# A change to a kernel

A Trainium2 kernel in raw Bass. Each change is traced through the code before it is run; then its result is given, and at the end why.

## The inputs

From the reference program:

~~~python
kernel_name = 'mk_pixart_seq_d4_seqx_r4_d05e4d'
~~~

The reference program's inputs, by name, type and shape:

~~~text
x: float32 [2, 1024, 256]
ctx_1024: float32 [2, 64, 256]
cond_1024: float32 [2, 256]
L0_xcond_Wq: float32 [256, 256]
L0_xcond_bq: float32 [256]
L0_xcond_Wkv: float32 [256, 512]
L0_xcond_bkv: float32 [512]
L0_xcond_Wp: float32 [256, 256]
L0_xcond_bp: float32 [256]
L0_xcond_Wss_q: float32 [256, 512]
L0_xcond_bss_q: float32 [512]
L0_xcond_Wss_kv: float32 [256, 512]
L0_xcond_bss_kv: float32 [512]
L1_xcond_ln_gamma: float32 [256]
L1_xcond_ln_beta: float32 [256]
L1_xcond_Wq: float32 [256, 256]
L1_xcond_Wk: float32 [256, 256]
L1_xcond_Wv: float32 [256, 256]
L1_xcond_router_W: float32 [768, 3]
L1_xcond_router_b: float32 [3]
L1_xcond_e_w1: float32 [3, 768, 512]
L1_xcond_e_b1: float32 [3, 512]
L1_xcond_e_w2: float32 [3, 512, 256]
L1_xcond_e_b2: float32 [3, 256]
L1_xcond_gate_w1: float32 [768, 256]
L1_xcond_gate_b1: float32 [256]
L1_xcond_gate_w2: float32 [256, 256]
L1_xcond_gate_b2: float32 [256]
L1_xcond_out_w: float32 [256, 256]
L1_xcond_out_b: float32 [256]
L2_xcond_W_mod: float32 [256, 1536]
L2_xcond_b_mod: float32 [1536]
L2_xcond_W_qkv: float32 [256, 768]
L2_xcond_b_qkv: float32 [768]
L2_xcond_W_proj: float32 [256, 256]
L2_xcond_b_proj: float32 [256]
L2_xcond_W_qc: float32 [256, 256]
L2_xcond_b_qc: float32 [256]
L2_xcond_W_kvc: float32 [256, 512]
L2_xcond_b_kvc: float32 [512]
L2_xcond_W_cproj: float32 [256, 256]
L2_xcond_b_cproj: float32 [256]
L2_xcond_W_mlp1: float32 [256, 1024]
L2_xcond_b_mlp1: float32 [1024]
L2_xcond_W_mlp2: float32 [1024, 256]
L2_xcond_b_mlp2: float32 [256]
L3_xcond_w_ada: float32 [256, 2304]
L3_xcond_b_ada: float32 [2304]
L3_xcond_w_qkv: float32 [256, 768]
L3_xcond_b_qkv: float32 [768]
L3_xcond_w_so: float32 [256, 256]
L3_xcond_b_so: float32 [256]
L3_xcond_w_q: float32 [256, 256]
L3_xcond_b_q: float32 [256]
L3_xcond_w_kv: float32 [256, 512]
L3_xcond_b_kv: float32 [512]
L3_xcond_w_co: float32 [256, 256]
L3_xcond_b_co: float32 [256]
L3_xcond_w_m1: float32 [256, 2048]
L3_xcond_b_m1: float32 [2048]
L3_xcond_w_m2: float32 [1024, 256]
L3_xcond_b_m2: float32 [256]
~~~

## The kernel

This version passes the check below. Parts that the changes do not touch are left out, as marked.

~~~python
from contextlib import ExitStack
import numpy as np
import concourse.bass as bass
import concourse.mybir as mybir
F32 = mybir.dt.float32
F32R = mybir.dt.float32r
ALU = mybir.AluOpType
ACT = mybir.ActivationFunctionType
X = mybir.AxisListType.X
P = 128
D = 256
KC = D // P
B = 2
L = 1024
T = L // P
NB = 2
TB = T // NB
BLK = TB * P
H = 16
HD = D // H
HC = P // HD
S = 64
SHIFT = 64
E = 3
RH = 512
MC = E * RH // P
HID = 1024
NC_HID = HID // P
TOPK = 16
VS = HD + 1
QK_SCALE = float(HD) ** -0.5
L1_SCALE = float(D) ** -0.5
EPS5, EPS6 = 1e-5, 1e-6
LOWEST = -3.4028234663852886e38
M_SC_Q, M_SH_Q, M_SC_KV, M_SH_KV = 0, 2, 4, 6
M_SH_A, M_SC_A, M_G_A, M_SH_M, M_SC_M, M_G_M = 8, 10, 12, 14, 16, 18
M3_SH_SA, M3_SC_SA, M3_G_SA, M3_SH_CA, M3_SC_CA, M3_G_CA, M3_SH_ML, M3_SC_ML, M3_G_ML = range(20, 38, 2)
N_MOD = 38
M_BG = 38
GATED = (M_G_A, M_G_M, M3_G_SA, M3_G_CA, M3_G_ML)
SCALES = (M_SC_Q, M_SC_KV, M_SC_A, M_SC_M, M3_SC_SA, M3_SC_CA, M3_SC_ML)
M_HB = 48
N_MC = 62
C_BQ0, C_BP0, C_BK0, C_GAMMA, C_BETA, C_GB2, C_OUTB = range(62, 76, 2)
C_BQ2, C_BK2, C_BQC, C_BKC, C_BCP, C_BM1 = 76, 78, 80, 82, 84, 86
C_BQ3, C_BK3, C_BQ3C, C_BK3C, C_BM13 = 94, 96, 98, 100, 102
C_COND, C_B2 = 118, 122
N_COL = 128
N_LN, N_Q, N_RES = 8, 3, 8
N_HT = 2 * N_LN + 2
NP = H // 2
N_RING = 2 + H * T + NP
N_KEY = 4 * T * NP + 2 * NP
KA = 3 * HD + 2
N_SPR = 12 * 16
N_FIRST = N_SPR + 2 * 16
# ... lines 57 to 63 stand in the diff
N_POOL3 = 5
N_DVE3 = NB * NC_HID - N_POOL3
YT_ORDER = {1: 0, 4: 1, 7: 2}
N_ROW = 8
R_G_A, R_G_SA, R_G_CA, R_BP0, R_B_A, R_BCP, R_B_SA, R_B_CA = range(N_ROW)
def turns_before(m):
    return sum(2 * T * p + T * half + 9 < m for p in range(NP) for half in range(2))
TAIL = UNITS - LEAD
TAIL_KEY = 2 * TAIL + turns_before(UNITS)
def key_entries(p, half):
    return 2 * max(0, 2 * T * p + T * half + 10 - LEAD) + 2 * p + half + 1
def key_bank(n):
    k = n - TAIL_KEY
    spare = [4 + (TAIL_KEY + i + 2) % 3 for i in range(3)] + [1, 3]
    return 4 + (n + 2) % 3 if k < 0 else spare[k % 5]
def bursts_of(n):
    u = n % (2 * T)
    if n < 4 or u == 4:
        return ()
    return {5: (n - 5,), 6: (n - 5,), 7: (n - 5, n - 4)}.get(u, (n - 4,))
def bursts_at_end(n):
    first = (NP - 1) * T
    return {2 * first + 2: (first - 1,), 2 * first + 4: (), 2 * first + 6: (first, first + 1)}.get(n, (n // 2 - 2,))
def build(nc, out, g):
    es = ExitStack()
    with es:
        base = (nc.sbuf_base + 63) // 64 * 64
        top = [base]
        def at(name, shape, dt, offset):
            return nc.alloc_sbuf_tensor_at(name, shape, dt, offset=offset)
        def keep(name, shape, dt=F32):
            size = int(np.prod(shape[1:])) * 4
            o = top[0]
            top[0] = o + (size + 31) // 32 * 32
            return at(name, shape, dt, o)
        def region(size):
            o = top[0]
# ... lines 101 to 140 left out
        mxT = keep("mxT", [2 * T, 2, P], F32R)
        filler = keep("filler", [P, BLK], F32R)
        row_of = keep("row_of", [P, B * N_ROW], F32R)
        row_hl = keep("row_hl", [P, D], F32R)
# ... lines 145 to 147 left out
        RA = region(40 * 1024 + 64)
# ... lines 149 to 221 left out
        qx = at("qx", [P, 4, L], F32R, RA)
# ... lines 223 to 247 left out
        ps = es.enter_context(nc.psum_tensor("ps", [P, 8, 512], F32))
# ... lines 249 to 271 left out
        ot_turned, passed = sem("ot_turned"), sem("passed")
        fill_ld, spread_ld, mrow_ld = sem("fill_ld"), [sem(f"spread_ld{i}") for i in range(3)], [sem("mrow_ld0"), sem("mrow_ld1")]
# ... lines 274 to 280 left out
        v_done, v_ready, v2_clear = sem("v_done"), sem("v_ready"), sem("v2_clear")
        ring_ready, ring_read, hi_ready, lo_ready, full_done, full_ready = (sem(n) for n in (
            "ring_ready", "ring_read", "hi_ready", "lo_ready", "full_done", "full_ready"))
        st_ready, st_read, pv2_done, acc_read, mt_ready = (sem(n) for n in (
            "st_ready", "st_read", "pv2_done", "acc_read", "mt_ready"))
# ... lines 286 to 289 left out
        gates_spread, gates_ready, gates_in = sem("gates_spread"), sem("gates_ready"), sem("gates_in")
# ... lines 291 to 316 left out
        def load_constants(eng):
            for tile, name in ((parity, "c_parity"), (head_mask, "c_head_mask"), (ones_ctx, "c_ones_ctx")):
                eng.dma_start(tile[:, :], g[name]).then_inc(consts_ld, 16)
            for i, name in enumerate(("L0_xcond_bkv", "L2_xcond_b_kvc", "L3_xcond_b_kv")):
                eng.dma_start(s_vb[:, i, :], g[name][D:2 * D].unsqueeze(0).broadcast_to([P, D])).then_inc(consts_ld, 16)
            for tile, name, a, z in ((vb2, "L2_xcond_b_qkv", 2 * D, 3 * D), (vb3, "L3_xcond_b_qkv", 2 * D, 3 * D),
                                     (rb, "L1_xcond_router_b", 0, E)):
                eng.dma_start(tile[:, :], g[name][a:z].unsqueeze(0).broadcast_to([P, z - a])).then_inc(consts_ld, 16)
# ... lines 325 to 331 left out
        def _(sp):
# ... lines 333 to 336 left out
                xb, o = g["x"][b, :, :], TB * ((2 * b + k) % 3)
                if k == 0:
                    sp.dma_start(x[:, o:o + TB, :], xb[SHIFT:SHIFT + BLK, :].rearrange("(t p) d -> p t d", p=P)).then_inc(x_ld[b][0], 16)
                else:
                    sp.dma_start(x[:, o:o + TB - 1, :], xb[SHIFT + BLK:L - SHIFT, :].rearrange("(t p) d -> p t d", p=P)).then_inc(x_ld[b][1], 16)
                    sp.dma_start(x[0:SHIFT, o + TB - 1, :], xb[L - SHIFT:L, :]).then_inc(x_ld[b][1], 16)
                    sp.dma_start(x[SHIFT:P, o + TB - 1, :], xb[0:SHIFT, :]).then_inc(x_ld[b][1], 16)
            load_x(0, 0)
            load_x(0, 1)
            for e in range(E):
                sp.dma_start(s_an[:, e, :, :], rows(g["L1_xcond_e_w1"][e, 2 * D:3 * D, :])).then_inc(s_an_ld, 16)
            sp.dma_start(s_gan[:, :, :], rows(g["L1_xcond_gate_w1"][2 * D:3 * D, :])).then_inc(s_an_ld, 16)
            sp.dma_start(s_ran[:, :, :], rows(g["L1_xcond_router_W"][2 * D:3 * D, :])).then_inc(s_an_ld, 16)
            for e in range(E):
                sp.dma_start(s_ev[:, e, :, :], rows(g["L1_xcond_e_w1"][e, D:2 * D, :])).then_inc(s_ev_ld, 16)
            sp.dma_start(s_gev[:, :, :], rows(g["L1_xcond_gate_w1"][D:2 * D, :])).then_inc(s_ev_ld, 16)
            sp.dma_start(s_rev[:, :, :], rows(g["L1_xcond_router_W"][D:2 * D, :])).then_inc(s_ev_ld, 16)
            def load_ra():
                for tile, name in ((wq0, "L0_xcond_Wq"), (wp0, "L0_xcond_Wp")):
                    sp.dma_start(tile[:, :, :], rows(g[name])).then_inc(wq_ld, 16)
                for tile, name in ((wg2, "L1_xcond_gate_w2"), (wout, "L1_xcond_out_w")):
                    sp.dma_start(tile[:, :, :], rows(g[name])).then_inc(ra_ld, 16)
                sp.dma_start(wqk2[:, :, :], rows(g["L2_xcond_W_qkv"][:, 0:2 * D])).then_inc(ra_ld, 16)
                sp.dma_start(wv2[:, :, :], rows(g["L2_xcond_W_qkv"][:, 2 * D:3 * D])).then_inc(ra_ld, 16)
                for e in range(E):
                    sp.dma_start(w1[:, e, :, :], rows(g["L1_xcond_e_w1"][e, 0:D, :])).then_inc(ra_ld, 16)
                sp.dma_start(wg1[:, :, :], rows(g["L1_xcond_gate_w1"][0:D, :])).then_inc(ra_ld, 16)
                sp.dma_start(w2[:, :, :], g["L1_xcond_e_w2"].rearrange("e (k p) n -> p (e k) n", p=P)).then_inc(ra_ld, 16)
            load_ra()
            load_x(1, 0)
            sp.wait_ge(set_act, 7)
            sp.dma_start(vw2[S:2 * S, 0, :], vw2[0:S, 0, :]).then_inc(ev_doubled, 16)
            sp.dma_start(vw2[0:S, 1, :], vw2[S:2 * S, 1, :]).then_inc(ev_doubled, 16)
            for b in range(B):
                sp.wait_ge(w2_done, b * 2 * MC + 2 * MC)
                sp.wait_ge(re_done, b * 2 * E + 2 * E)
                for tile, name in ((wproj, "L2_xcond_W_proj"), (wqc, "L2_xcond_W_qc"), (wcp, "L2_xcond_W_cproj"),
# ... lines 374 to 379 stand in the diff
                sp.dma_start(w3b[:, :, :], rows(g["L3_xcond_w_m2"])).then_inc(rc2_ld, 16)
                if b + 1 < B:
                    sp.wait_ge(w32_done, b * NB * NC_HID + NC_HID)
                    load_ra()
                ob, o0, o1 = out[b, :, :], TB * (2 * b % 3), TB * ((2 * b + 1) % 3)
                sp.wait_ge(x_final, b * NB + 1)
                sp.dma_start(ob[SHIFT:SHIFT + BLK, :].rearrange("(t p) d -> p t d", p=P), x[:, o0:o0 + TB, :]).then_inc(out_stored[0], 16)
                if b + 1 < B:
                    sp.wait_ge(out_stored[0], b * 16 + 16)
                    load_x(b + 1, 1)
                sp.wait_ge(x_final, b * NB + 2)
                sp.dma_start(ob[SHIFT + BLK:L - SHIFT, :].rearrange("(t p) d -> p t d", p=P), x[:, o1:o1 + TB - 1, :]).then_inc(out_stored[1], 16)
                sp.dma_start(ob[L - SHIFT:L, :], x[0:SHIFT, o1 + TB - 1, :]).then_inc(out_stored[1], 16)
                sp.dma_start(ob[0:SHIFT, :], x[SHIFT:P, o1 + TB - 1, :]).then_inc(out_stored[1], 16)
            sp.wait_ge(out_stored[0], B * 16)
            sp.wait_ge(out_stored[1], B * 48)
        @block.tensor
        def _(pe):
            def linear(bank, w, m, src, each=None):
                for c in range(KC):
                    if each is not None:
                        pe.wait_ge(each[0], each[1] + c + 1)
                    ins = pe.matmul(ps[:, bank, :], w[:, c, m * P:(m + 1) * P], src[:, c, :],
                                    start=c == 0, stop=c == KC - 1)
                return ins
            pe.wait_ge(ident_ld, 16)
            pe.wait_ge(set_dve, 1)
            for v in range(3):
                for c in range(KC):
                    ins = pe.transpose(ps[:, 1 + v, c * P:(c + 1) * P], s_xh[:, v, c * P:(c + 1) * P], ident[:, :])
            ins.then_inc(set_pe, 1)
            pe.wait_ge(s_q_ld, 16)
            for i in range(KC):
                for j in range(KC):
                    ins = pe.transpose(ps[:, 6, (j * KC + i) * P:(j * KC + i + 1) * P], s_q1[:, i, j * P:(j + 1) * P], ident[:, :])
            ins.then_inc(set_pe, 1)
            pe.wait_ge(rows_ld[0], 12 * 16)
# ... lines 417 to 506 left out
            for b in range(B):
# ... lines 508 to 533 left out
                def projection(row, k, w, src, bank, sources):
                    column = row_of[:, N_ROW * b + row:N_ROW * b + row + 1].broadcast_to([P, P])
                    for j in range(TB // 2):
                        if j == 0 and sources[0] is not None:
                            pe.wait_ge(*sources[0])
                        pe.matmul(ps[:, bank + j, :], column, row_hl[:, :].unsqueeze(1).broadcast_to([P, 2, D]), start=True, stop=False)
# ... lines 540 to 661 left out
                def turn_evidence(k):
                    pe.wait_ge(p1_ready, b * NB + k + 1)
                    pe.sem_inc(passed, 1)
# ... lines 665 to 684 left out
                def turn_logits(k):
# ... lines 686 to 688 left out
                    pe.sem_inc(passed, 1)
# ... lines 690 to 810 left out
                pe.wait_ge(v_ready, b * 3 + 1)
                linear(2, wqk2, KC, hT[:, 0]).then_inc(full_done, 1)
                def full_step(j, cols=slice(0, BLK)):
                    qk, k, c = j // 2 % 2, j // 4, j % 2
                    ins = pe.matmul(ps[:, (7, 6, 7, 6)[j // 2], cols], wqk2[:, c, (qk * KC + 1) * P:(qk * KC + 2) * P], hT[:, k, c, cols],
                                    start=c == 0 and cols.start == 0, stop=c == KC - 1 and cols.stop == BLK)
                    if c == KC - 1 and cols.stop == BLK:
                        ins.then_inc(full_done, 1)
                full_step(0)
                full_step(1)
                ln(2, 1)
                full_step(2)
# ... lines 823 to 830 left out
                def take_key():
                    n = keys[0]
                    keys[0] += 1
                    if n < TAIL_KEY + 3:
                        if n >= 3:
                            pe.wait_ge(st_read, b * N_KEY + n - 2)
                    elif n < TAIL_KEY + 5:
                        pe.wait_ge(ring_read, b * N_RING + uses[0])
                    else:
                        pe.wait_ge(st_read, b * N_KEY + n - 4)
                    return key_bank(n)
                def query_scores(p, u):
                    bank = take()
                    if p == 0:
                        for e in range(2):
                            r, t, half = slice(64 * e, 64 * e + 3 * HD), u // T * TB + u % TB, u % T // TB
                            ins = pe.matmul(ps[:, bank + e, :], qx[r, 0, t * P:(t + 1) * P], kx[r, 0, half * 512:(half + 1) * 512],
                                            start=True, stop=True)
                    else:
                        e, t = 1 - u % 2, u // 2
                        r = slice(64 * e, 64 * e + 3 * HD)
                        for half in range(2):
                            ins = pe.matmul(ps[:, bank + half, :], qx[r, p % 4, t * P:(t + 1) * P], kx[r, p % 4, half * 512:(half + 1) * 512],
                                            start=True, stop=True)
                    ins.then_inc(ring_ready, 1)
                def turn_maxima(p, half):
                    bank = take_key()
                    pe.wait_ge(mt_ready, b * 2 * NP + 2 * p + half + 1)
                    pe.transpose(ps[0:2 * T, bank, 0:P], mhl[:, p % 2, half, :, :, :].rearrange("p e i t -> p (e i t)").bitcast(F32), ident[:, :]).then_inc(st_ready, 1)
                def key_scores(p, u, i):
                    half, e, kc = u // T, u % 2, 2 * (u % T // 2) + i
# ... lines 862 to 864 left out
                    pe.matmul(ps[:, bank, :], kx[r, p % 4, kc * P:(kc + 1) * P], qx[r, p % 4, half * 512:(half + 1) * 512],
                              start=True, stop=True).then_inc(st_ready, 1)
                def weigh_values(w, i):
                    p, half, kc = w // T, w % T // TB, 2 * (w % TB) + i
                    pe.wait_ge(st_read, b * N_KEY + entry_of[2 * w + 1])
                    if w == 2 and i == 0:
                        pe.wait_ge(v_ready, b * 3 + 3)
                    if kc == 0 and half == 0 and p >= 1:
                        pe.wait_ge(acc_read, b * NP + p)
                    for e in range(2):
                        weights = pt[:, (2 * w + e) % 8, i * BLK:(i + 1) * BLK].rearrange("p (j a c) -> p j a c", a=2, c=P)
                        for part in range(2):
                            o = 32 * (2 * e + part)
                            ins = pe.matmul(ps[o:o + 32, 7, half * 2 * P:(half + 1) * 2 * P], v2[:, kc, VS * (2 * p + e):VS * (2 * p + e) + 32],
                                            weights[:, :, part, :], start=kc == 0 and half == 0, stop=kc == T - 1 and half == 1)
                    if i == 1:
                        ins.then_inc(pv2_done, 1)
                def finish(p):
                    bank = take()
                    pe.wait_ge(acc_read, b * NP + p + 1)
                    for j in range(TB):
                        ins = pe.transpose(ps[:, bank, j * P:(j + 1) * P], accS[:, p % 2, j * P:(j + 1) * P], ident[:, :])
                    ins.then_inc(ring_ready, 1)
                linear(take() + 1, wqk2, KC, hT[:, 1], (hT_ready, b * 2 * N_HT + 10)).then_inc(ring_ready, 1)
                linear(take() + 1, wqk2, 0, hT[:, 1]).then_inc(ring_ready, 1)
                full_step(3)
                values(1, (0,))
                pe.wait_ge(v2_clear, b + 1)
                first = N_SPR // 2
                loads = {1: 3 * b * N_SPR + N_SPR, 2: 2 * b * N_SPR + N_SPR, 3: b * (first + 2 * N_SPR) + first + N_SPR, 4: 3 * b * N_SPR + 2 * N_SPR,
                         5: 2 * b * N_SPR + 2 * N_SPR, 6: b * (first + 2 * N_SPR) + first + 2 * N_SPR, 7: 3 * b * N_SPR + 3 * N_SPR}
                for n in range(-LEAD, TAIL):
                    (p, u), m = divmod(n, 2 * T), n + LEAD
                    q, at_m = divmod(m, 2 * T)
                    if n >= 0:
                        if n == 0:
                            pe.wait_ge(gates_ready, b + 1)
                        elif n == 1:
                            pe.wait_ge(full_ready, b * 4 + 4)
                        elif n == 6 * T:
                            pe.wait_ge(fill_ld, b * N_FILL + N_FILL)
                        if u % T == 0:
                            pe.wait_ge(mrow_ld[u // T], (b * NP + p + 1) * N_MROW)
                        key_scores(p, u, 0)
                    if m == 0:
                        pe.wait_ge(first_ld, b * N_FIRST + N_FIRST)
                    elif m == TB:
                        pe.wait_ge(fill_ld, b * N_FILL + N_SPR // 2)
                    elif m == T:
                        pe.wait_ge(spread_ld[0], b * (first + 2 * N_SPR) + first)
                    elif m == 9:
                        pe.wait_ge(full_ready, b * 4 + 2)
                        turn_maxima(0, 0)
                    elif at_m == 0:
                        pe.wait_ge(spread_ld[q % 3], loads[q])
                    query_scores(q, at_m)
                    left, right = slice(0, 2 * P), slice(2 * P, BLK)
                    if m < 6:
# ... lines 923 to 953 stand in the diff
                    if at_m == 9 and 1 <= q < NP:
                        turn_maxima(q, 0)
                    elif at_m == 1 and 1 <= q <= NP:
                        turn_maxima(q - 1, 1)
                    if u == 13 and p >= 1:
                        finish(p - 1)
                for n in range(TAIL, UNITS, 2):
                    p, u = divmod(n, 2 * T)
                    if u % T == 0:
                        pe.wait_ge(mrow_ld[u // T], (b * NP + p + 1) * N_MROW)
                    for i in range(2):
                        for j in range(2):
                            key_scores(p, u + j, i)
                    for w in bursts_at_end(n):
                        for i in range(2):
                            weigh_values(w, i)
                    if n == TAIL:
                        turn_maxima(NP - 1, 1)
                    if u == 12:
                        finish(p - 1)
                for w in (UNITS // 2 - 2, UNITS // 2 - 1):
                    for i in range(2):
                        weigh_values(w, i)
                finish(NP - 1)
                assert uses == [N_RING] and keys == [N_KEY]
                for k in range(NB):
                    pe.wait_ge(ring_read, b * N_RING + N_RING)
                    for c in range(KC):
                        for t in range(TB):
                            ins = pe.transpose(ps[:, 4 * k + c, t * P:(t + 1) * P], xhat[:, TB * k + t, c * P:(c + 1) * P], ident[:, :])
                        ins.then_inc(ot_turned, 1)
                pe.wait_ge(rc1_ld, b * 9 * 16 + 9 * 16)
                pe.wait_ge(gates_in, b * 3 + 3)
                h0 = b * 2 * N_HT + 12
                projection(R_B_A, 0, wproj, hT, 2, (None, (hT_ready, h0 + 1), (hT_ready, h0 + 2)))
                projection(R_B_A, 1, wproj, hT, 6, (None, (hT_ready, h0 + 3), (hT_ready, h0 + 4)))
                context_attention(1, 3, 8, wqc, 3, wcp)
# ... lines 991 to 1065 left out
                def window_scores(u):
# ... lines 1067 to 1074 left out
                    for odd in range(2):
# ... lines 1076 to 1078 left out
                        for r in range(4):
                            rows = slice(32 * r, 32 * r + 32)
                            ins = pe.matmul(ps[:, 4 + r, odd * P:(odd + 1) * P], minus_max[rows, c, odd * S:odd * S + 1].broadcast_to([32, P]), maxW[rows, k, o:o + P], start=False, stop=True)
# ... lines 1082 to 1152 left out
                def top_turn(t):
# ... lines 1154 to 1156 left out
                    for half in range(2):
                        if half and t:
                            pe.wait_ge(to_ready, t0 + t)
                        for j in range(4):
                            ins = pe.transpose(ps[:, 2 + half, j * P:(j + 1) * P], prob3[:, (t + 2) % 3, (4 * half + j) * P:(4 * half + j + 1) * P], ident[:, :])
# ... lines 1162 to 1289 left out
        def _(act):
# ... lines 1291 to 1311 left out
            for bb in range(B):
                for c in range(KC):
                    col = C_COND + bb * KC + c
                    ins = act.activation(s_crep[:, c, bb, :], colT[:, col:col + 1].broadcast_to([P, P]), ACT.Copy)
# ... lines 1316 to 1334 left out
            for b in range(B):
# ... lines 1336 to 1441 left out
                def high_part(qk, k, bank):
                    col = (C_BQ2, C_BK2)[qk]
                    affine(dense[2 * qk][:, k * BLK:(k + 1) * BLK], ps[:, bank, :], 1.0, colT[:, col:col + 1]).then_inc(hi_ready, 1)
                for qk in range(2):
                    act.wait_ge(full_done, b * 6 + qk + 1)
                    high_part(qk, 0, 2 * qk)
                ln(2, 1, (mod, M_SC_A, M_SH_A))
                def next_key():
                    n = keys[0]
                    keys[0] += 1
                    act.wait_ge(st_ready, b * N_KEY + n + 1)
                    return key_bank(n)
                def maximum_rows(half):
                    act.activation(mxT[:, half, :], ps[0:2 * T, next_key(), 0:P], ACT.Copy).then_inc(st_read, 1)
                def probabilities(n, i):
                    bank = next_key()
                    if n % 2 == 0 and i == 0 and n >= 8:
                        act.wait_ge(pv2_done, b * T * NP + n // 2 - 3)
                    act.activation(pt[:, n % 8, i * 512:(i + 1) * 512], ps[:, bank, :], ACT.Exp, scale=QK_SCALE).then_inc(st_read, 1)
                def outputs(p):
                    act.wait_ge(pv2_done, b * T * NP + T * p + T)
                    if p >= 2:
                        act.wait_ge(ring_ready, u0 + turned[p - 2])
                    act.activation(accS[:, p % 2, :], ps[:, 7, :], ACT.Copy).then_inc(acc_read, 1)
                def full_part(qk, k, bank):
                    col = (C_BQ2, C_BK2)[qk] + 1
                    affine(full[qk][:, k, :], ps[:, bank, :], 1.0, colT[:, col:col + 1]).then_inc(full_ready, 1)
                act.wait_ge(ring_ready, u0 + 1)
                high_part(1, 1, 1)
                act.wait_ge(ring_ready, u0 + 2)
                high_part(0, 1, 3)
                act.wait_ge(full_done, b * 6 + 4)
                full_part(0, 0, 7)
                full_part(1, 0, 6)
                act.wait_ge(v_done, b * NB + NB)
                act.wait_ge(v2_clear, b + 1)
                for j in range(2):
# ... lines 1479 to 1488 stand in the diff
                scored = 2
                for n in range(-LEAD, UNITS):
                    (p, u), m = divmod(n, 2 * T), n + LEAD
                    q, at_m = divmod(m, 2 * T)
                    if m < UNITS:
                        scored += 1
                    if 0 <= n < TAIL:
                        probabilities(n, 0)
                        probabilities(n, 1)
                    elif n >= TAIL and n % 2:
                        for i in range(2):
                            for unit in (n - 1, n):
                                probabilities(unit, i)
                    if at_m == 9 and 1 <= q < NP:
                        maximum_rows(0)
                    elif at_m == 1 and 1 <= q <= NP:
                        maximum_rows(1)
                    if u == 3 and p >= 1:
                        outputs(p - 1)
                    if u == 13 and p >= 1:
                        scored += 1
                        turned[p - 1] = scored
                outputs(NP - 1)
                for k in range(NB):
                    for c in range(KC):
                        act.wait_ge(ot_turned, b * NB * KC + k * KC + c + 1)
                        act.activation(hT[:, k, c, :], ps[:, 4 * k + c, :], ACT.Copy).then_inc(hT_ready, 1)
                context_attention(1, 3, None, C_BQC, 4, (mod, M_SC_M, M_SH_M))
                n0 = b * NB * NC_HID
                def mlp_out(done, k, scale, bias):
                    act.wait_ge(done, n0 + k * NC_HID + NC_HID)
                    residual(k, 4 + 2 * k, scale, bias)
                for n in range(NB * NC_HID):
                    act.wait_ge(h2_done, n0 + n + 1)
                    if n >= 4:
                        act.wait_ge(w22_done, n0 + n - 3)
                    m = n % NC_HID
# ... lines 1526 to 1576 left out
                def turned(t):
                    for half in range(2):
                        act.wait_ge(tp_turned, 2 * t0 + 2 * t + half + 1)
                        if t >= 2:
                            act.wait_ge(tpv_done, t0 + t - 1)
                        act.activation(probT[:, t % 2, 4 * half:4 * half + 4, :], ps[:, 2 + half, :].rearrange("p (j q) -> p j q", q=P), ACT.Copy).then_inc(tpT_ready, 1)
# ... lines 1583 to 1665 left out
        def _(dve):
# ... lines 1667 to 1681 left out
            dve.memset(row_hl[64:, :].bitcast(F32), 0.0)
# ... lines 1683 to 1714 left out
            dve.tensor_copy(filler[:, :].rearrange("p (a q) -> p a q", q=P), ident[:, :].unsqueeze(1).broadcast_to([P, TB, P]))
            dve.tensor_tensor(row_of[:, :], ident[:, 0:B * N_ROW], ident[:, 32:32 + B * N_ROW], ALU.add).then_inc(set_dve, 1)
# ... lines 1717 to 1732 left out
            def pair_keys(b, i):
                for c in range(KC):
                    ins = dve.tensor_tensor(kpair[:, c, :, :], kT2[:, i, c, b, :].unsqueeze(1).broadcast_to([P, 2, S]),
                                            parity[:, :].unsqueeze(2).broadcast_to([P, 2, S]), ALU.mult)
                ins.then_inc(kpair_ready, 1)
            def plus_biases(first, bank, lot, lots, chunks):
                n = lots * chunks
                rows = ps[:, bank, :].rearrange("p (q i s) -> p s i q", q=4, i=4)
                return dve.tensor_tensor(mod2[:, :, first:first + n].rearrange("p b (i q) -> p b i q", q=chunks),
                                         rows[:, 0:B, lot:lot + lots, 0:chunks],
                                         colT[:, first:first + n].rearrange("p (i q) -> p i q", q=chunks).unsqueeze(1).broadcast_to([P, B, lots, chunks]), ALU.add)
# ... lines 1744 to 1758 left out
            for i, m in enumerate(GATED):
                o = M_BG + KC * i
                ins = dve.tensor_tensor(mod2[:, :, o:o + KC], mod2[:, :, m:m + KC],
                                        colT[:, o:o + KC].unsqueeze(1).broadcast_to([P, B, KC]), ALU.mult)
            link(ins)
            for dup in range(2):
                to = s_cols[:, :, 32 * dup:32 * dup + B * N_ROW].rearrange("p c (b j) -> p b j c", j=N_ROW)
                dve.tensor_copy(to[:, :, R_G_A, :], mod2[:, :, M_G_A:M_G_A + KC])
                dve.tensor_copy(to[:, :, R_G_SA, :], mod2[:, :, M3_G_SA:M3_G_SA + KC])
                dve.tensor_copy(to[:, :, R_G_CA, :], mod2[:, :, M3_G_CA:M3_G_CA + KC])
                dve.tensor_copy(to[:, :, R_BP0, :], colT[:, C_BP0:C_BP0 + KC].unsqueeze(1).broadcast_to([P, B, KC]))
                dve.tensor_copy(to[:, :, R_BCP, :], colT[:, C_BCP:C_BCP + KC].unsqueeze(1).broadcast_to([P, B, KC]))
# ... lines 1771 to 1794 left out
            link(dve.tensor_copy(row_hl[0:64, :], ps[0:64, 0, 0:D]))
            dve.tensor_tensor(row_hl[32:64, :], ps[32:64, 0, 0:D], row_hl[32:64, :].bitcast(F32), ALU.subtract).then_inc(set_dve, 1)
            dve.wait_ge(set_dve, 14)
            normalise(0, 0, 1)
            for b in range(B):
# ... lines 1800 to 1815 left out
                def build_keys(i):
                    for c in range(KC):
                        dve.tensor_tensor(kblk[:, c, :, :], kT[:, i, c, :].unsqueeze(1).broadcast_to([P, HC, S]),
                                                head_mask[:, :].unsqueeze(2).broadcast_to([P, HC, S]), ALU.mult)
                    dve.tensor_copy(vx[:, :, 0:2 * HD], v_ctx[:, i, :, :])
                    dve.tensor_copy(vx[:, :, 2 * HD:], ones_ctx[:, :].unsqueeze(1).broadcast_to([P, HC, 64 - 2 * HD])).then_inc(kblk_ready, 1)
                def outputs(t, bank, u0, done, turned, ready):
# ... lines 1823 to 1828 left out
                    dve.tensor_tensor(o_tok[:, t % 2, :].rearrange("p (j a d) -> p j a d", j=HC, a=2), o[:, :, 0:2 * HD].rearrange("p j (a d) -> p j a d", a=2),
                                      r.unsqueeze(3).broadcast_to([P, HC, 2, HD]), ALU.mult).then_inc(ready, 1)
# ... lines 1831 to 1855 left out
                def evidence_centre(k):
# ... lines 1857 to 1859 left out
                    dve.tensor_tensor(p1[:, k, :, 0, :], sc, r1m[:, k, :].unsqueeze(2).broadcast_to([P, TB, S]), ALU.subtract).then_inc(p1_sub, 1)
                def evidence_divide(k):
# ... lines 1862 to 1864 left out
                    for copy in (1, 0):
                        ins = dve.tensor_tensor(p1[:, k, :, copy, :], p1[:, k, :, 0, :], r1m[:, k, :].unsqueeze(2).broadcast_to([P, TB, S]), ALU.mult)
# ... lines 1867 to 1875 left out
                def logits_centre(k):
                    dve.wait_ge(lg_done, b * NB + k + 1)
                    link(dve.tensor_tensor(lg[:, :, 0:E], ps[:, 2 + 3 * k, 0:TB * E].rearrange("p (t e) -> p t e", e=E),
                                           rc[:, :].unsqueeze(1).broadcast_to([P, TB, E]), ALU.add))
                    link(dve.tensor_tensor(lg[:, :, 0:E], lg[:, :, 0:E], evidence(k)[:, :, S:], ALU.add))
                    link(dve.tensor_reduce(rm[:, k, :], lg[:, :, 0:E], X, ALU.max))
                    dve.tensor_tensor(lg[:, :, 0:E], lg[:, :, 0:E], rm[:, k, :].unsqueeze(2).broadcast_to([P, TB, E]), ALU.subtract).then_inc(lg_sub, 1)
                def logits_divide(k):
# ... lines 1884 to 1886 left out
                    for o in (32, 0):
                        ins = dve.tensor_tensor(lg[:, :, o:o + E], lg[:, :, 0:E], rm[:, k, :].unsqueeze(2).broadcast_to([P, TB, E]), ALU.mult)
# ... lines 1889 to 1928 left out
                def add_v2(k):
                    dve.wait_ge(v_done, b * NB + k + 1)
                    for j in range(2):
                        t = TB * k + 2 * j
                        ins = dve.tensor_tensor(v2[:, t:t + 2, 0:H * VS].rearrange("p t (h d) -> p t h d", d=VS)[:, :, :, 0:HD], ps[:, 2 + 2 * k + j, :].rearrange("p (t h d) -> p t h d", t=2, d=HD),
                                                vb2[:, :].rearrange("p (h d) -> p h d", d=HD).unsqueeze(1).broadcast_to([P, 2, H, HD]), ALU.add)
                    ins.then_inc(v_ready, 1)
# ... lines 1936 to 2002 left out
                def maxima(p, half):
                    dve.wait_ge(ring_read, u0 + uses[0])
                    top = mm[:, p % 2, :, half * TB:(half + 1) * TB]
                    if p == 0:
                        link(dve.tensor_tensor(top, mmq[:, 0, :, :], mmq[:, 1, :, :], ALU.max))
                    link(dve.tensor_copy(mhl[:, p % 2, half, :, 0, :], top))
                    dve.tensor_tensor(mhl[:, p % 2, half, :, 1, :], top, mhl[:, p % 2, half, :, 0, :].bitcast(F32), ALU.subtract).then_inc(mt_ready, 1)
                def finish(p):
                    acc = place()[:, 0, :].rearrange("p (j e h c) -> p j e h c", j=TB, e=2, h=2)
                    link(dve.reciprocal(fr[:, p % 2, :, :].rearrange("p j (e h) -> p j e h", h=2), acc[:, :, :, :, HD]))
                    for half in range(2):
                        ins = dve.tensor_tensor(xhat[:, half::2, 2 * HD * p:2 * HD * (p + 1)].rearrange("p t (e d) -> p t e d", d=HD),
                                                acc[:, :, :, half, 0:HD],
                                                fr[:, p % 2, :, :].rearrange("p j (e h) -> p j e h", h=2)[:, :, :, half].unsqueeze(3).broadcast_to([P, TB, 2, HD]), ALU.mult)
# ... lines 2017 to 2022 left out
                for n in range(-LEAD, UNITS):
                    (p, u), m = divmod(n, 2 * T), n + LEAD
# ... lines 2025 to 2031 left out
                finish(NP - 1)
# ... lines 2033 to 2061 left out
                def add_v3(k):
                    dve.wait_ge(v3_done, b * NB + k + 1)
                    for j in range(2):
                        t = TB * k + 2 * j
                        for odd in range(2):
                            o = HD * odd
                            ins = dve.tensor_tensor(
                                v3[:, t:t + 2, :, :].rearrange("p t (j o) d -> p t j o d", o=2)[:, :, :, odd, o:o + HD],
                                ps[:, 6 - 2 * k + j, :].rearrange("p (t j d) -> p t j d", t=2, d=2 * HD)[:, :, :, o:o + HD],
                                vb3[:, :].rearrange("p (j d) -> p j d", d=2 * HD)[:, :, o:o + HD].unsqueeze(1).broadcast_to([P, 2, H // 2, HD]), ALU.add)
# ... lines 2072 to 2108 left out
                def best(t):
                    dve.wait_ge(ts_read, t0 + t + 1)
                    dve.sem_inc(passed, 1)
# ... lines 2112 to 2114 left out
                def mark(t):
# ... lines 2116 to 2119 left out
                    dve.sem_inc(passed, 1)
# ... lines 2121 to 2203 left out
        def _(pool):
# ... lines 2205 to 2213 left out
            for b in range(B):
                def ln(i, blocks=range(NB)):
                    for k in blocks:
                        pool.wait_ge(ve_ready, b * 2 * N_LN + 2 * i + k + 1)
                        pool.tensor_tensor(rstd[:, k, :], ve[:, k, :], minus_half[:, :], ALU.pow).then_inc(rstd_ready, 1)
                ln(0)
                pool.wait_ge(xhat_ready, b * 2 * N_LN * TB + 2 * TB)
                if b == 0:
                    pool.wait_ge(ev_doubled, 32)
                else:
                    pool.wait_ge(w32_done, b * NB * NC_HID)
                pool.tensor_copy(vw[:, :], vw2[:, b, :]).then_inc(vw_hi, 1)
                pool.wait_ge(vw_hi, b + 1)
                pool.tensor_tensor(vw[S:2 * S, :], vw2[S:2 * S, b, :], vw[S:2 * S, :].bitcast(F32), ALU.subtract).then_inc(vw_ready, 1)
                pool.wait_ge(vw_ready, b + 1)
                pool.wait_ge(ra_ld, b * N_RA + N_RA)
                pool.sem_inc(passed, 1)
                for i, (parts, w, dims) in enumerate(((w1p, w1, "p e c n -> p (e c n)"), (w2p, w2, "p m n -> p (m n)"))):
                    hi, lo, whole = (t[(slice(None),) * len(t.shape)].rearrange(dims) for t in (parts[0], parts[1], w))
                    pool.tensor_copy(hi, whole).then_inc(weight_hi, 1)
                    pool.wait_ge(weight_hi, b * 7 + i + 1)
                    pool.tensor_tensor(lo, whole, hi.bitcast(F32), ALU.subtract).then_inc(e_split, 1)
                ln(1)
                ln(2, (0,))
                def part(qk, part, p, cols, done):
                    wide = (qx, kx)[qk]
                    for e in range(2):
                        r = 32 * (p % 4) + HD * e
                        for i in range(3):
                            if ((0, 1, 0), (0, 0, 1))[qk][i] == part:
                                pool.dma_start(wide[64 * e + HD * i:64 * e + HD * (i + 1), p % 4, cols], dense[2 * qk + part][r:r + HD, cols]).then_inc(done, 16)
                def spread(p, qks=range(2)):
                    if p == NP // 2:
                        pool.wait_ge(lo_ready, b * 4 + 4)
                    if p >= 4:
                        pool.wait_ge(st_ready, b * N_KEY + 4 * T * (p - 3) + turns_before(2 * T * (p - 3) + LEAD - 1))
                        pool.sem_inc(passed, 1)
# ... lines 2251 to 2262 stand in the diff
                pool.sem_inc(passed, 1)
                for e in range(2):
                    pool.dma_start(kx[64 * e + 3 * HD:64 * e + KA, 0:3, :], g["c_fill"][:, 0:3, :]).then_inc(first_ld, 16)
                pool.wait_ge(hi_ready, b * 6 + 1)
                part(0, 0, 0, low, first_ld)
                ln(2, (1,))
                pool.wait_ge(hi_ready, b * 6 + 2)
                part(1, 0, 0, low, first_ld)
                pool.wait_ge(y_turned, b * 4 * N_RES + 8)
                pool.sem_inc(passed, 1)
                pool.memset(v2[:, :, H * VS:], 0.0)
                pool.memset(v2[:, :, 0:H * VS].rearrange("p t (h d) -> p t h d", d=VS)[:, :, :, HD:VS], 1.0).then_inc(v2_clear, 1)
                pool.wait_ge(lo_ready, b * 4 + 1)
                part(0, 1, 0, low, first_ld)
                pool.wait_ge(lo_ready, b * 4 + 2)
                part(1, 1, 0, low, first_ld)
                pool.wait_ge(hi_ready, b * 6 + 3)
                part(1, 0, 0, high, fill_ld)
                pool.wait_ge(ring_read, b * N_RING + 1)
                part(1, 1, 0, high, fill_ld)
                pool.wait_ge(hi_ready, b * 6 + 4)
                part(0, 0, 0, high, spread_ld[0])
                pool.wait_ge(ring_read, b * N_RING + 2)
                part(0, 1, 0, high, spread_ld[0])
                spread(1)
                pool.wait_ge(v_done, b * NB + NB)
                pool.wait_ge(fill_ld, b * N_FILL + N_SPR // 2)
                pool.sem_inc(passed, 1)
# ... lines 2291 to 2297 stand in the diff
                        v_in = v2[:, TB:T, 0:H * VS].rearrange("p t (h d) -> p t h d", d=VS)[:, :, :, 0:HD]
                        pool.tensor_tensor(v_in, v_in, vb2[:, :].rearrange("p (h d) -> p h d", d=HD).unsqueeze(1).broadcast_to([P, TB, H, HD]), ALU.add).then_inc(v_ready, 1)
                    elif p == 1:
                        pool.wait_ge(full_ready, b * 4 + 4)
                        pool.wait_ge(first_ld, b * N_FIRST + N_FIRST)
                        pool.wait_ge(fill_ld, b * N_FILL + N_FILL)
                        pool.wait_ge(spread_ld[0], b * (N_SPR // 2 + 2 * N_SPR) + N_SPR // 2 + N_SPR)
                        pool.wait_ge(spread_ld[1], 3 * b * N_SPR + N_SPR)
                        pool.wait_ge(spread_ld[2], 2 * b * N_SPR + N_SPR)
                        pool.sem_inc(passed, 1)
                        for qk in range(2):
                            pool.tensor_copy(dense[2 * qk][:, :].rearrange("p (k q) -> p k q", k=NB), full[qk]).then_inc(hi_ready, 1)
                            pool.wait_ge(hi_ready, b * 6 + 4 + qk + 1)
# ... lines 2311 to 2317 stand in the diff
                        spread(4)
                    elif p + 3 < NP:
                        spread(p + 3, (1,))
                    if p in (1, 2, 3):
                        if p == 1:
                            pool.wait_ge(gates_ready, b + 1)
                            pool.wait_ge(rc1_ld, b * 9 * 16 + 9 * 16)
                            pool.sem_inc(passed, 1)
                        w = (wproj, wso, wco)[p - 1]
                        pool.tensor_tensor(w[:, :, :], w[:, :, :], gates[:, p - 1, :].unsqueeze(1).broadcast_to([P, KC, D]), ALU.mult).then_inc(gates_in, 1)
                ln(3)
                pool.wait_ge(pv2_done, b * T * NP + T * NP)
                pool.wait_ge(xhat_ready, b * 2 * N_LN * TB + 8 * TB)
                pool.wait_ge(rc1_ld, b * 9 * 16 + 9 * 16)
                pool.sem_inc(passed, 1)
                for i, (parts, w) in enumerate(((w1s, wm1), (w2s, wm2))):
                    pool.tensor_copy(parts[:, 0, :, :], w[:, :, :]).then_inc(weight_hi, 1)
                    pool.wait_ge(weight_hi, b * 7 + 2 + i + 1)
                    pool.tensor_tensor(parts[:, 1, :, :], w[:, :, :], parts[:, 0, :, :].bitcast(F32), ALU.subtract).then_inc(w_split, 1)
                def split3(i, hi, lo, whole):
                    pool.tensor_copy(hi, whole).then_inc(weight_hi, 1)
                    pool.wait_ge(weight_hi, b * 7 + 4 + i + 1)
                    pool.tensor_tensor(lo, whole, hi.bitcast(F32), ALU.subtract).then_inc(w3_split, 1)
                pool.wait_ge(rc2_ld, b * 32 + 32)
                pool.wait_ge(w_split, b * 2 + 2)
                pool.sem_inc(passed, 1)
                split3(0, w3ap[0][:, :, :], w3ap[1][:, :, :], w3a[:, :, :])
                pool.wait_ge(q_done, b * 4 * N_Q + 8)
                pool.sem_inc(passed, 1)
                split3(1, w3b_hi[0][:, :, :], w3b_lo[:, 0:NC_HID // 2, :], w3b[:, 0:NC_HID // 2, :])
                ln(4)
                ln(5, (0,))
                pool.wait_ge(h2_done, b * NB * NC_HID + NB * NC_HID)
                pool.sem_inc(passed, 1)
                pairs = v3[:, :, :, :].rearrange("p t (j o) d -> p (t j) o d", o=2)
                pool.memset(pairs[:, :, 0, HD:2 * HD], 0.0)
                pool.memset(pairs[:, :, 1, 0:HD], 0.0).then_inc(v3_clear, 1)
                ln(5, (1,))
                pool.wait_ge(v3_ready, b * NB + NB)
                pool.sem_inc(passed, 1)
# ... lines 2358 to 2360 left out
                def centre(t):
                    pool.wait_ge(top_marked, t0 + t + 1)
                    sc = prob3[:, (t + 2) % 3, :].rearrange("p (h s) -> p h s", s=S)
                    pool.tensor_tensor(sc, sc, m8[:, t % 2, :, 0].unsqueeze(2).broadcast_to([P, H, S]), ALU.subtract).then_inc(top_sub, 1)
# ... lines 2365 to 2428 left out
~~~

## The check

Each version is built for the chip and then run in the instruction-level simulator with its race detector on. The run must end, and the outputs must be finite and agree with the reference within bounds. A version can fail by a data race, a semaphore race, a deadlock, NaN or inf, wrong values, a read of memory that it has not written, or a refusal by the build. The simulator fills memory that was never written with NaN and refuses most reads of bytes that still belong to an earlier tile. The race detector takes semaphore waits and drains, with what follows from them, as order. Queue order serves between TensorE's matmuls and transposes, except in the row-tile case below; on another engine it does not order a compute instruction's write after an earlier compute instruction's read, whatever the distance. It also counts as data races, when nothing orders them, two engines on one PSUM bank and 32-partition quadrant, reads included; two matmuls from different row tiles of one tiling mode into one bank and quadrant; and two Pool instructions in which different Q7 cores both read or both write the same 16 partitions, the cores being counted from each operand's start partition. A wait on an engine's compute instruction covers its earlier compute instructions. Most reads of SBUF or PSUM bytes last written under another tensor's name are refused, padding included.

## Change 1, to the kernel above

~~~diff
--- before.py
+++ after.py
@@ -57,7 +57,7 @@
 N_FILL = N_SPR // 2 + 2 * 16
 N_MROW = 2 * 16
 UNITS = H * T
-LEAD = 14
+LEAD = 12
 N_RA = 9 * 16
 N_UNIT = T * KC
 N_CU = NB * KC
@@ -374,6 +374,12 @@
                                    (wm1, "L2_xcond_W_mlp1"), (wm2, "L2_xcond_W_mlp2"), (wqkv3, "L3_xcond_w_qkv"),
                                    (wso, "L3_xcond_w_so"), (wq3, "L3_xcond_w_q"), (wco, "L3_xcond_w_co")):
                     sp.dma_start(tile[:, :, :], rows(g[name])).then_inc(rc1_ld, 16)
+                for p in range(NP):
+                    for half in range(2):
+                        sp.wait_ge(st_read, b * N_KEY + key_entries(p, half))
+                        for e in range(2):
+                            r = 64 * e + 3 * HD
+                            sp.dma_start(qx[r:r + 2, p % 4, half * BLK:(half + 1) * BLK].rearrange("r (t c) -> r t c", c=P).bitcast(F32), mxT[T * e:T * (e + 1), half, :].bitcast(F32)).then_inc(mrow_ld[half], 16)
                 sp.wait_ge(ring_read, b * N_RING + N_RING)
                 sp.wait_ge(pv2_done, b * T * NP + T * NP)
                 sp.dma_start(w3a[:, :, :], rows(g["L3_xcond_w_m1"])).then_inc(rc2_ld, 16)
@@ -923,31 +929,28 @@
                         values(1, (1 + m // 2,), (m % 2,))
                     elif m == 6:
                         pe.wait_ge(full_ready, b * 4 + 1)
-                        full_step(4, left)
+                        full_step(4)
                     elif m == 7:
-                        full_step(4, right)
-                        full_step(5, left)
+                        full_step(5)
                     elif m == 8:
-                        full_step(5, right)
+                        pe.wait_ge(v_ready, b * 3 + 2)
+                        for j in range(3):
+                            o = N_ROW * b + R_G_A + j
+                            ins = pe.matmul(ps[:, 4 + j // 2, j % 2 * D:(j % 2 + 1) * D], row_of[:, o:o + 1].broadcast_to([P, P]), row_hl[:, :], start=True, stop=True)
+                        ins.then_inc(gates_spread, 1)
                     elif m == 9:
                         pe.wait_ge(st_read, b * N_KEY + 1)
                         full_step(6, left)
                     elif m == 10:
                         full_step(6, right)
+                        full_step(7, left)
                     elif m == 11:
-                        full_step(7, left)
-                        pe.wait_ge(v_ready, b * 3 + 2)
-                        for j in range(3):
-                            o = N_ROW * b + R_G_A + j
-                            ins = pe.matmul(ps[:, 4 + j // 2, j % 2 * D:(j % 2 + 1) * D], row_of[:, o:o + 1].broadcast_to([P, P]), row_hl[:, :], start=True, stop=True)
-                        ins.then_inc(gates_spread, 1)
-                    elif m == 12:
                         full_step(7, right)
-                    elif m == 13:
-                        pe.wait_ge(full_ready, b * 4 + 3)
                     if n >= 0:
                         key_scores(p, u, 1)
-                    if 13 <= m and n < 4:
+                    if n == 0:
+                        pe.wait_ge(full_ready, b * 4 + 3)
+                    if 0 <= n < 4:
                         keep_busy(7, 2)
                     for i in bursts_of(n):
                         weigh_values(i // 2, i % 2)
@@ -1479,10 +1482,10 @@
                     ins = act.activation(v2[:, TB + 2 * j:TB + 2 * j + 2, 0:H * VS].rearrange("p t (h d) -> p t h d", d=VS)[:, :, :, 0:HD],
                                          ps[:, 4 + j, :].rearrange("p (t h d) -> p t h d", t=2, d=HD), ACT.Copy)
                 ins.then_inc(v_ready, 1)
-                maximum_rows(0)
                 act.wait_ge(gates_spread, b + 1)
                 act.activation(gates[:, 0:2, :], ps[:, 4, :].rearrange("p (j n) -> p j n", j=2), ACT.Copy)
                 act.activation(gates[:, 2, :], ps[:, 5, 0:D], ACT.Copy).then_inc(gates_ready, 1)
+                maximum_rows(0)
                 act.wait_ge(full_done, b * 6 + 6)
                 full_part(0, 1, 7)
                 full_part(1, 1, 6)
@@ -2251,12 +2254,6 @@
                     for qk in qks:
                         for i in range(2):
                             part(qk, i, p, slice(0, L), spread_ld[p % 3])
-                def maximum_rows(p, half):
-                    pool.wait_ge(st_read, b * N_KEY + key_entries(p, half))
-                    pool.sem_inc(passed, 1)
-                    for e in range(2):
-                        r = 64 * e + 3 * HD
-                        pool.dma_start(qx[r:r + 2, p % 4, half * BLK:(half + 1) * BLK].rearrange("r (t c) -> r t c", c=P), mxT[T * e:T * (e + 1), half, :]).then_inc(mrow_ld[half], 16)
                 low, high = slice(0, BLK), slice(BLK, L)
                 pool.wait_ge(h1_done, b * NB * MC + NB * MC)
                 pool.wait_ge(w2_done, b * NB * MC + NB * MC)
@@ -2291,7 +2288,6 @@
                 for e in range(2):
                     pool.dma_start(kx[64 * e + 3 * HD:64 * e + KA, 3, :], g["c_fill"][:, 3, :]).then_inc(fill_ld, 16)
                 for p in range(NP):
-                    maximum_rows(p, 0)
                     if p == 0:
                         spread(2)
                         pool.wait_ge(v_ready, b * 3 + 2)
@@ -2311,7 +2307,6 @@
                             pool.tensor_tensor(dense[2 * qk + 1][:, :].rearrange("p (k q) -> p k q", k=NB), full[qk], dense[2 * qk][:, :].rearrange("p (k q) -> p k q", k=NB).bitcast(F32), ALU.subtract).then_inc(lo_ready, 1)
                     elif p + 3 < NP:
                         spread(p + 3, (0,))
-                    maximum_rows(p, 1)
                     if p == 0:
                         spread(3)
                     elif p == 1:
~~~

### Trace

1. The hunks in order:
 - `LEAD` goes 14 → 12, which feeds `TAIL`, `TAIL_KEY`, `key_entries` and the loop ranges.
 - SP gains 16 × 2 DMAs `mxT` → `qx` rows 48:50 and 112:114, behind `st_read`, incrementing `mrow_ld[half]`. Both sides are bitcast to F32.
 - PE: `full_step(4..7)` (banks 7, 6) and the gate matmuls (banks 4, 5) move into m = 6..11; the `full_ready` 3 wait moves to n == 0; `keep_busy` runs at n = 0..3.
 - ACT: `maximum_rows(0)` moves after the gate copies.
 - Pool: the `maximum_rows` helper and its two calls per `p` go, with their `st_read` waits.

2. Key counts. `TAIL` = 128 − 12 = 116. `turns_before(128)` is 8 (16p+9 ≤ 121) plus 7 (16p+17 ≤ 113) = 15, so `TAIL_KEY` = 247. `N_KEY` = 256 + 16 = 272; the remaining 25 are 24 scores and one turn. `key_entries(0,0)` = 0 + 1 = 1. `key_entries(0,1)` = 2·6 + 2 = 14, which matches scores n = 0..5 plus two turns. `key_entries(7,1)` = 236 + 16 = 252: 232 + 4 scores at n = 116, 117, 15 turns and the last turn. ACT reads that turn at m = 129, n = 117, after its four probabilities, as PE issues it. The counts agree.

3. Do the bursts still cover every value group? The main loop ends at n = 115 with index 111, that is w = 55. The tail gives 116: (), 118: (56, 57), 120..126: 58..61, then 62 and 63. All are covered. Group 56 waits `acc_read` 7, which ACT gives at n = 115 after `pv2_done` 56; PE reaches that at n = 115. No cycle appears.

4. PSUM at the start of the loop. `key_bank(0)` = 6, and turn (0,0) follows `full_ready` 2. `full_step(6, left)` into bank 6 follows `st_read` 1. The gate matmuls into banks 4 and 5 at m = 8 follow `v_ready` 2, given by ACT's copy out of banks 4 and 5. Keys 1 and 2 use banks 4 and 5 at n = 0, after `gates_ready`. Key 3 uses bank 6 at n = 1, after `full_ready` 4. `keep_busy(7, 2)` follows `full_ready` 3, when bank 7 has been read. The banks are guarded.

5. Does ACT's new order hang? It waits `gates_spread` (PE m = 8) before the turn of m = 9. PE's `st_read` 1 wait comes after both were issued. ACT then waits `full_done` 6, issued at m = 11, before PE's `mrow_ld[0]` wait at n = 0. SP needs only `st_read`, and it already stands past the rc1 loads. This part moves.

6. The SP transfers. `mxT` half 0 is rewritten for p+1 by the turn at n = 16p + 13, after PE waited `mrow_ld[0]` at n = 16p; half 1 at 16p + 21 against 16p + 8. Increments of one half are therefore separated by PE's wait, and each wait asks for the full 32 of two DMAs. The Trainium skill states that only the full count of a DMA shows that its data landed, and the full count is used here. The old `qx` rows of p − 4 were read before the turn the DMA waits on. F32 to F32 is a plain copy, which suits HWDGE.

7. Now the waits that left Pool. For p = 0 the old sequence was `maximum_rows(0,0)`, `spread(2)`, `v_ready` 2, the add into `v2`, `maximum_rows(0,1)`, `spread(3)`. The second call waited `st_read` ≥ `key_entries(0,1)`, with LEAD 14 equal to 2·4 + 2 = 10, reached only after PE passed m = 17. In the new sequence `spread(3)` has only `v_ready` 2 and earlier waits before it, since the `p >= 4` wait in `spread` does not apply.

8. Which semaphore does `spread(3)` increment? `spread_ld[3 % 3]` = `spread_ld[0]`, by 12 DMAs × 16 = 192. That same semaphore counts `part(0, 0, 0, high, spread_ld[0])` and `part(0, 1, 0, high, spread_ld[0])`: 4 + 2 DMAs, 96. PE at m == T = 8 does `pe.wait_ge(spread_ld[0], b * (first + 2 * N_SPR) + first)`, threshold 96 for b = 0, and means the six high-half query DMAs.

9. Is PE's m = 8 wait ordered before `spread(3)`? Pool's waits before it are `v_done` 2 (values finish at m = 5), `fill_ld` ≥ 96, and `v_ready` 2 (an ACT copy that follows `v_done`). All are satisfiable with PE at m = 6 or 7. On PE the `spread_ld[0]` wait stands earlier in m = 8 than the gate matmuls, so nothing from the gates reaches Pool first.

10. Does Pool itself see the 96 arrive before issuing `spread(3)`? It waits `fill_ld`, another semaphore. `spread_ld[0]` is waited on Pool only in the `p == 1` branch, after `spread(3)`. The Trainium skill says DMAs of one issuing engine need not complete in issue order, and that two in flight on one semaphore can fill each other's count. So increments from `spread(3)` can contribute to the 96 while some of the slot-0 `high` copies are still unlanded. Then `query_scores(0, 8)` and later reads of `qx[r, 0, t * P:(t + 1) * P]` for t ≥ 4 are not protected.

11. Does a parallel case show that this order mattered? `fill_ld` is shared between the high key parts (96) and the `c_fill` loads. There `pool.wait_ge(v_done, ...)` proves that PE, past m = 5, has met its m = 4 wait on `fill_ld`. No such line precedes `spread(3)`. For the other two semaphores, `spread(4)` and `spread(5)` carry the `st_ready` wait, which follows PE's m = 16 and m = 32 waits; those close.

12. A second possible loss: `qx` slot 3 in RA might overlie `wqk2`, still read at m = 11. The offsets (lines 149 to 221) are left out, so this is not counted.

13. Weighing: counts, banks and the SP path hold. The fault is that `spread(3)` increments `spread_ld[0]` unordered with PE's wait for 96 at m = 8, in both batches, and the detector counts a wait that different increments can meet. A stale read of `qx` would be its consequence. The forecast is a semaphore race.

Verdict before the run: it fails with a semaphore race (chance of passing: 6 in 100).

### Result

The version failed with a semaphore race.

~~~text
SemaphoreRace: Pool (I-16061) increments semaphore 197:spread_ld0 from 96 to 112 and is not ordered after PE (I-1436)'s wait for it >= 96, which can be met by Pool (I-16023) (incremented it to 16), Pool (I-16024) (incremented it to 32), Pool (I-16025) (incremented it to 48), Pool (I-16026) (incremented it to 64), Pool (I-16028) (incremented it to 80), Pool (I-16029) (incremented it to 96) and also by Pool (I-16024) (incremented it to 32), Pool (I-16025) (incremented it to 48), Pool (I-16026) (incremented it to 64), Pool (I-16028) (incremented it to 80), Pool (I-16029) (incremented it to 96) and this update: on hardware the wait may pass after either.
~~~

## Trying a fix

Steps 7 to 10 and 13 found this: Pool's increment of `spread_ld0` from 96 to 112 is `spread(3)`, unordered with PE's wait for 96. Restoring only the `st_read` wait at `spread(3)` supplies PE order past m = 8 and, for step 12, past m = 11.

~~~diff
--- before.py
+++ after.py
@@ -2309,4 +2309,6 @@
                         spread(p + 3, (0,))
                     if p == 0:
+                        pool.wait_ge(st_read, b * N_KEY + key_entries(0, 1))
+                        pool.sem_inc(passed, 1)
                         spread(3)
                     elif p == 1:
~~~

`key_entries(0, 1)` is 14, the turn PE issues at m = 17, so `spread(3)` follows the m = 8 wait and every `full_step`. PE needs only `spread(1)`, `v_ready` 3 and SP's rows before that turn, all supplied earlier, so no cycle appears. `spread(2)` also lost its wait for `st_read` 1. Its own semaphore is safe, but an overlay in the left-out offsets could still race. Later spreads keep their `st_ready` waits. Chance of passing: 80 in 100.

The patched version passed the check.

The run confirms a cure: `spread(3)` again follows a wait behind PE's m = 8 wait; the patched version was not run on a chip. For the semaphore alone, `st_read` 1 would do, so Pool gives up issuing `spread(3)` before the m = 17 turn. `spread(2)` drew no report without its lost wait. The forecast's "PE needs only" is false: `gates_ready` and `full_ready` 4 also come first, and `v_ready` 3 only at m = 20.

## Why change 1 failed

In the passing kernel `maximum_rows(0, 0)` waited on Pool for `st_read` 1. ACT gives it after PE's turn at m = 9, behind the m = 8 wait, so that first call already protected the count.

The deciding rule is the race detector's: an increment that could meet a wait must be ordered after that wait, or after the increments that the wait counted. On a chip PE could pass early and read stale `qx` slot 0.

The trace in hindsight. The forecast was right. Steps 8 to 10 decided it and hold.

Step 7 lists both lost calls but gives only the second one's wait; the first one's, `st_read` 1, already ordered `spread(3)` after m = 9.

Step 12 rested on left-out lines and stays open for the failing version: in the patched one `spread(3)` comes after `st_read` 14, past m = 11. The unordered increment in batch b = 1, which step 13 claims, was not run to a message. The patched version has the key counts, banks and SP transfers of steps 2 to 6 unchanged, and the simulator accepts them.

To carry over. When DMAs move to another queue, list the waits that leave with them and, for each later increment of a reused DMA semaphore on the old queue, find the remaining line that orders it after the earlier wait on that semaphore, or after the increments which that wait counted.
